# A change to a kernel

A Trainium2 kernel in raw Bass. Each change is traced through the code before it is run; then its result is given, and at the end why.

## The inputs

From the reference program:

~~~python
kernel_name = 'mk_seq_postln_d1_jaxref_r4_fd86f1'
_drawn_inputs = setup_inputs
def setup_inputs(seed: int=0):
    np.random.seed(seed)
    _w = jnp.asarray
    def _L0_attn_setup():
        import math
        import jax, jax.numpy as jnp
        import numpy as np
        N_HEADS = 16
        D_EMBED = 256
        key = jax.random.key(seed)
        ks = jax.random.split(key, 5)
        b, l, d = (2, 512, D_EMBED)
        return {'x': jax.random.normal(ks[0], (b, l, d), dtype=jnp.float32), 'w_in': jax.random.normal(ks[1], (3 * d, d), dtype=jnp.float32) * 0.02, 'b_in': jax.random.normal(ks[2], (3 * d,), dtype=jnp.float32) * 0.02, 'w_out': jax.random.normal(ks[3], (d, d), dtype=jnp.float32) * 0.02, 'b_out': jax.random.normal(ks[4], (d,), dtype=jnp.float32) * 0.02}
    _L0_attn_in = _L0_attn_setup()
    def _L0_ffn_setup():
        import jax, jax.numpy as jnp
        import numpy as np
        N_HEAD = 16
        N_ACTIVE = 4
        D_MODEL = 256
        D_ATTN = 64
        B = 4
        S = 512
        key = jax.random.key(seed)
        ks = jax.random.split(key, 6)
        sc = 1.0 / np.sqrt(D_MODEL).astype(np.float32)
        return {'x': jax.random.normal(ks[0], (B, S, D_MODEL), jnp.float32), 'Wq': jax.random.normal(ks[1], (D_MODEL, N_HEAD * D_ATTN), jnp.float32) * sc, 'bq': jnp.zeros((N_HEAD * D_ATTN,), jnp.float32), 'Wk': jax.random.normal(ks[2], (D_MODEL, N_HEAD * D_ATTN), jnp.float32) * sc, 'bk': jnp.zeros((N_HEAD * D_ATTN,), jnp.float32), 'Wv': jax.random.normal(ks[3], (D_MODEL, N_HEAD * D_ATTN), jnp.float32) * sc, 'bv': jnp.zeros((N_HEAD * D_ATTN,), jnp.float32), 'Wr': jax.random.normal(ks[4], (D_MODEL, N_HEAD), jnp.float32) * sc, 'br': jnp.zeros((N_HEAD,), jnp.float32), 'Wo': jax.random.normal(ks[5], (N_ACTIVE * D_ATTN, D_MODEL), jnp.float32) * (1.0 / np.sqrt(N_ACTIVE * D_ATTN).astype(np.float32)), 'bo': jnp.zeros((D_MODEL,), jnp.float32)}
    _L0_ffn_in = _L0_ffn_setup()
    _d = {'L0_attn_x': _L0_attn_in['x'], 'L0_attn_w_in': _L0_attn_in['w_in'], 'L0_attn_b_in': _L0_attn_in['b_in'], 'L0_attn_w_out': _L0_attn_in['w_out'], 'L0_attn_b_out': _L0_attn_in['b_out'], 'L0_ffn_Wq': _L0_ffn_in['Wq'], 'L0_ffn_bq': _L0_ffn_in['bq'], 'L0_ffn_Wk': _L0_ffn_in['Wk'], 'L0_ffn_bk': _L0_ffn_in['bk'], 'L0_ffn_Wv': _L0_ffn_in['Wv'], 'L0_ffn_bv': _L0_ffn_in['bv'], 'L0_ffn_Wr': _L0_ffn_in['Wr'], 'L0_ffn_br': _L0_ffn_in['br'], 'L0_ffn_Wo': _L0_ffn_in['Wo'], 'L0_ffn_bo': _L0_ffn_in['bo']}
    _x0 = _d['L0_attn_x']
    _d['L0_attn_x'] = jax.random.normal(jax.random.fold_in(jax.random.key(seed), 1), (4, 2048, 256), dtype=_x0.dtype)
    del _x0
    return _d
def setup_inputs(seed=0):
    import zlib
    import numpy as np
    out = dict(_drawn_inputs(seed))
    spreads = {'L0_ffn_bq': (0.0, 0.8),
     'L0_ffn_bk': (0.0, 0.8),
     'L0_ffn_bv': (0.0, 0.1),
     'L0_ffn_br': (0.0, 0.1),
     'L0_ffn_bo': (0.0, 0.1)}
    factors = {'L0_attn_b_in': 5.613}
    for name, (base, spread) in spreads.items():
        noise = np.random.default_rng([zlib.crc32(name.encode()), seed]).standard_normal(out[name].shape)
        drawn = base * np.exp(spread * noise) if base else spread * noise
        out[name] = jnp.asarray(drawn.astype(out[name].dtype))
    for name, factor in factors.items():
        out[name] = (out[name] * factor).astype(out[name].dtype)
    return out
~~~

## The kernel

This version passes the check below. Parts that the changes do not touch are left out, as marked.

~~~python
import concourse.bass as bass
from concourse import mybir
from collections import defaultdict
from contextlib import ExitStack
F32 = mybir.dt.float32
BF16 = mybir.dt.bfloat16
U32 = mybir.dt.uint32
I32 = mybir.dt.int32
ALU = mybir.AluOpType
ACT = mybir.ActivationFunctionType
AX = mybir.AxisListType
P = 128
B, L, D = 4, 2048, 256
NT = L // P
KC = D // P
CH = 512
NCH = L // CH
TPC = CH // P
AH, AD = 16, D // 16
GH = P // AD
FH, FD = 4, 64
NR = 16
LV = 3
Q_LEVEL = (0, 0, 0, 1, 1, 2)
K_LEVEL = (0, 1, 2, 0, 1, 0)
SK = len(Q_LEVEL) * AD
TILE = 1024
HALF = L // TILE
EPS = 1e-5
PAIRS = FH // 2
GROUPS = PAIRS * NCH
STEPS = L // P
P_SLOTS = 5
DVE_ADDS = (9, 11, 13, 15)
DVE_READS = (DVE_ADDS[0] - 1,) + DVE_ADDS
A_TILES = AH * NT * HALF
HEAD_TILES = NT * HALF
ROWS = AH * NT
ROW_SLOTS = 3
LOWS = 4
CHUNK_ROW = [ROWS - NT + (c + 1) * TPC - 1 for c in range(NCH)]
CHUNK_LAST = [A_TILES - HEAD_TILES + (c + 1) * TPC * HALF - 1 for c in range(NCH)]
RING = 8
BURST = 4
BURSTS = STEPS // BURST
AHEAD = 32
EARLY = 8
ROUNDS = {0: "TSSTSTSTVVVV", 12: "AASTAASTSATASTAAAVVAAVAV", 16: "STAASTAASTAASTAAAVAVAAVAAVAA"}
LEAD = "SAAAASAAAASAAAASAAAATTTTVVVV"
HALVES = ("VP", "FV", "OP", "FO")
PARTS = {"QP": 2, "KP": 2, "FK": 2, "FQ": 2, "VP": 4, "FV": 4, "OP": 4, "FO": 4, "D": 2}
GAP = 0.6
URGENT = ("M", "J", "AT", "OT", "OP", "OPh", "X1", "RT")
PATIENT = {k: 20 for k in ("QP", "KP", "VP", "XT", "FK", "FQ", "FV", "OP", "FO", "OT", "X1", "D", "R", "RT")}
PATIENT.update({"FK": 30, "FQ": 30})
NEAR = 12
def tile_of(j):
    hd, k = divmod(j, HEAD_TILES)
    return hd, k // 4 * 2 + k % 2, k % 4 // 2
def work_lists():
    main, late, scores, products, inputs, tiles, seam = [], [], [], [], [], [], []
    def place(units, start, span):
        return [(start + span * i / len(units), u) for i, u in enumerate(units)]
    chunks = range(NCH)
    first = [("XT", 0, 0)]
    for c in chunks:
        first += [("QP", 0, 0, c)] + [("XT", 0, c + 1)] * (c + 1 < NCH) + [("KP", 0, 0, c)]
    inputs += place(first, -3, 1)
    rest = [u for c in chunks for u in (("QP", 0, 1, c), ("KP", 0, 1, c), ("VP", 0, c))]
    for b in range(1, B):
        for c in chunks:
            rest += [("XT", b, c)] + [(kind, b, h, c) for h in range(2) for kind in ("QP", "KP")] + [("VP", b, c)]
    inputs += place(rest, -0.97, 0.9)
    tiles += place([("A", 0, j) for j in range(A_TILES)], -1, 1)
    near = AHEAD / A_TILES
    rounds = GROUPS * STEPS // BURST
    behind = STEPS // BURST
    def spot_of(r, part):
        b, k = divmod(r, rounds)
        if b == B:
            return B + (k + part) / rounds
        return b + near + (1 - near) * (k + part) / rounds
    for b in range(B):
        if b + 1 < B:
            tiles += place([("A", b + 1, j) for j in range(AHEAD)], b, near)
        later = [u for c in range(NCH) for u in (("FK", b, 1, c), ("FV", b, c))] + [("FQ", b, 1, 0)]
        late += [(spot_of(b * rounds + behind * (i + 1) / len(later), 0.0), u) for i, u in enumerate(later)]
        main += [(spot_of(b * rounds + behind * g - behind / 2, 0), ("FQ", b, g % PAIRS, g // PAIRS)) for g in range(2, GROUPS)]
    given = [AHEAD] * B
    for r in range(B * rounds + behind):
        b, k = divmod(r, rounds)
        if r < behind or b == B - 1 and k < behind:
            spots = LEAD
        elif b + 1 < B:
            spots = ROUNDS[16 if A_TILES - given[b] > 12 * (rounds - k) - EARLY else 12]
        else:
            spots = ROUNDS[0]
        take = {"S": r * BURST, "T": r * BURST - STEPS, "V": r * BURST - STEPS}
        for i, kind in enumerate(spots):
            spot = spot_of(r, i / len(spots))
            if kind == "A":
                if b + 1 < B and given[b] < A_TILES:
                    tiles.append((spot, ("A", b + 1, given[b])))
                    given[b] += 1
                continue
            n = take[kind]
            take[kind] += 1
            if not 0 <= n < B * GROUPS * STEPS:
                continue
            at, step = divmod(n, STEPS)
            if kind != "S" and b == B - 1 and k < behind:
                spot = b + near * (k + i / len(spots)) / behind
            elif kind == "S" and b == B - 1:
                lead = STEPS + BURST
                m = n - b * GROUPS * STEPS
                spot = spot_of(r - 1, i / len(spots)) if m >= lead else spot_of(b * rounds, behind * m / lead)
            unit = (kind, at // GROUPS, at % GROUPS, step)
            (products if kind == "V" else scores).append((spot, unit))
            if kind == "T" and step == 0:
                main += [(spot, (m,) + unit[1:3]) for m in ("M", "BC")[:1 + (unit[1] == B - 1)]]
            if kind == "V" and at:
                was = ((at - 1) // GROUPS, (at - 1) % GROUPS)
                main += [(spot, ("D",) + was)] * (step == 3) + [(spot, ("R",) + was)] * (step == 6)
                if at // GROUPS + 1 < B:
                    main += [(spot, ("FO", was[0], was[1] // PAIRS))] * (step == 9 and was[1] % PAIRS == 1)
                else:
                    main += [(spot, ("FO",) + divmod((at - 2) // PAIRS, NCH))] * (step == 2 and at % PAIRS == 1)
    for b in range(B - 1):
        tiles += [(b + 0.9999, ("A", b + 1, j)) for j in range(given[b], A_TILES)]
    spot_a = {t[1:]: spot for spot, t in tiles}
    for b in range(B):
        done = [spot_a[b, j] for j in CHUNK_LAST]
        seam += [(done[c], (kind, b, c)) for c, kind in ((0, "OT"), (0, "OP"), (0, "X1"), (1, "OT"), (1, "OP"))]
        seam += [(done[c], (kind, b, c)) for c, kind in ((2, "OT"), (2, "OP"), (1, "X1"))]
        rest = [("OT", b, 3), ("OP", b, 3), ("X1", b, 2), ("X1", b, 3), ("RT", b)]
        rest += [("FK", b, 0, c) for c in range(NCH)] + [("FQ", b, 0, 0)]
        seam += place(rest, max(b, done[3]), near)
    main += [(B + 0.99, ("D", B - 1, GROUPS - 1)), (B + 0.99, ("R", B - 1, GROUPS - 1)), (B + 0.99, ("FO", B - 1, NCH - 1))]
    for units in (main, late, scores, products, tiles):
        units.sort(key=lambda entry: entry[0])
    for units in (main, late, inputs, seam):
        whole, units[:] = list(units), []
        for spot, t in whole:
            parts = PARTS.get(t[0], 1)
            units += [(spot + i * GAP / A_TILES, ("part", i) + t if i + 1 < parts else t) for i in range(parts)]
    return [main, scores, products, inputs, tiles, late, seam]
def plan():
    lists = work_lists()
    engine, cost, needs, banks_of, reader, extra = {}, {}, {}, {}, {}, {}
    def unit(name, us, after, late=0.0):
        engine[name], cost[name], needs[name], extra[name] = name[0], us, list(after), late
    def fill(tag, us, banks, after, read_by):
        parts = PARTS.get(tag[0], 1)
        for i in range(parts):
            name = ("PE",) + (("part", i) if i + 1 < parts else ()) + tag
            unit(name, us / parts, after if i == 0 else [])
            banks_of[name] = 0
            if tag[0] in HALVES and i % 2 == 0:
                banks_of[name] = 1
                reader[name] = read_by if i else read_by[:1] + (tag[0] + "h",) + tag[1:]
            elif i == 0:
                banks_of[name], reader[name] = banks, read_by
    pe = lambda *t: ("PE",) + t
    act = lambda *t: ("ACT",) + t
    dve = lambda *t: ("DVE",) + t
    pool = lambda *t: ("POOL",) + t
    sp = lambda *t: ("SP",) + t
    nm = lambda k, b, c: ((dve if k == "OP" and (c + 1 == NCH or b + 1 == B and c) or k == "FO" and b + 1 == B else pool)("NM", k, b, c))
    r_done = lambda b, g: (pool if b + 1 < B else dve)("R", b, g)
    y_done = lambda k, b, c: pool("YA", k, b, c) if b + 1 < B else dve(k, b, c)
    jobs = [t for at, t in lists[3] if t[0] == "XT"]
    norms = []
    for b in range(B):
        norms += [("OP", b, 0)] + [("FO", b - 1, 2)] * (b > 0) + [("OP", b, c) for c in range(1, NCH)]
        norms += [("FO", b - 1, 3)] * (b > 0) + [("FO", b, 0), ("FO", b, 1)]
    norms += [("FO", B - 1, 2), ("FO", B - 1, 3)]
    for i, job in enumerate(jobs):
        b, c = job[1:]
        unit(sp("LX", b, c), 0.6, [pe(*jobs[i - 2])] if i >= 2 else [], 3.0 if i >= 2 else 9.0)
        fill(job, 1.07, 2, [sp("LX", b, c)], act(*job))
        free = []
        if b:
            free = [pe(k, b - 1, h, c) for k in ("QP", "KP") for h in range(2)] + [pe("VP", b - 1, c)]
        unit(act(*job), 1.02, [pe(*job)] + free)
        fill(("VP", b, c), 3.72, 2, [act(*job)], act("VP", b, c))
        unit(act("VPh", b, c), 0.6, [pe("part", 1, "VP", b, c)] + ([sp("SV", "VP", *jobs[i - 2][1:])] if i >= 2 else []))
        unit(act("VP", b, c), 0.6, [pe("VP", b, c), act("VPh", b, c)])
        unit(pool("VP", b, c), 2.45, [act("VP", b, c)])
        unit(sp("SV", "VP", b, c), 0.6, [pool("VP", b, c)], 2.5)
        unit(sp("LV", b, c), 0.6, [sp("SV", "VP", b, c)] + ([pe("OT", b - 1, c)] if b else []), 3.0)
    halves = [t[1:] for at, t in lists[3] if t[0] == "QP"]
    for i, half in enumerate(halves):
        for kind, eng in (("QP", act), ("KP", act)):
            t, two = (kind,) + half, (kind,) + halves[i - 2]
            fill(t, 1.85, 1, [act("XT", half[0], half[2])], eng(*t))
            split = dve if kind == "QP" and half[:2] == (0, 0) else pool
            was = dve if kind == "QP" and two[1:3] == (0, 0) else pool
            unit(eng(*t), 0.6, [pe(*t)] + ([was("LV", *two)] if i >= 2 else []))
            unit(split("LV", *t), 3.4 if split is pool else 2.5, [eng(*t)] + ([sp("SV", *two)] if i >= 2 else []))
            unit(sp("SV", *t), 0.6, [split("LV", *t)], 2.5)
    for b in range(B):
        for hd in range(AH):
            k = b * AH + hd - 2
            free = [pe("A", k // AH, (k % AH + 1) * HEAD_TILES - 1)] if k >= 0 else []
            for load, what in (("LQ", "QP"), ("LK", "KP")):
                after = [sp("SV", what, b, hd // GH, c) for c in range(NCH)]
                unit(sp(load, b, hd), 2.9, after + free + ([sp("LK", b, hd - 1)] if hd and load == "LQ" else []), 2.5)
        for j in range(A_TILES):
            fill(("A", b, j), 0.47, 2, [sp("LQ", b, j // HEAD_TILES), sp("LK", b, j // HEAD_TILES)] if j % HEAD_TILES == 0 else [], dve("A", b, j))
            hd, t, half = tile_of(j)
            k = b * ROWS + hd * NT + t
            free = [dve("A", b, j - 2)] if half else [act("A", *divmod(k - ROW_SLOTS, ROWS))] if k >= ROW_SLOTS else []
            unit(dve("A", b, j), 1.17, [pe("A", b, j)] + free)
            if half:
                unit(act("A", b, hd * NT + t), 1.98, [dve("A", b, j)])
        for c in range(NCH):
            join = dve if b + 1 == B and c + 1 == NCH else pool
            unit(dve("J", b, c), 0.6, [act("A", b, CHUNK_ROW[c])] + ([pool("AT", b - 1, c)] if b else []))
            unit(join("AT", b, c), 1.3 if join is dve else 2.2, [dve("J", b, c), sp("LV", b, c)])
            fill(("OT", b, c), 1.07, 2, [join("AT", b, c)], act("OT", b, c))
            unit(act("OT", b, c), 1.02, [pe("OT", b, c)] + ([pe("OP", b, c - 1)] if c else [pe("FO", b - 2, NCH - 1)] if b >= 2 else []))
            fill(("X1", b, c), 1.07, 2, [nm("OP", b, c)], act("X1", b, c))
            free = []
            if b:
                free = [pe(k, b - 1, p, c) for k in ("FK", "FQ") for p in range(PAIRS)] + [pe("FV", b - 1, c), dve("RT", b - 1, 0)]
                free += [pe("FO", b - 1, c)] if c + 1 < NCH else []
            unit(act("X1", b, c), 1.5, [pe("X1", b, c)] + free)
        unit(dve("RT", b, 0), 0.2, [act("X1", b, NCH - 1)])
        fill(("RT", b), 0.3, 1, [dve("RT", b, 0)], dve("RT", b, 1))
        unit(dve("RT", b, 1), 0.6, [pe("RT", b)])
        unit(act("RT", b), 0.5, [dve("RT", b, 1)])
        unit(dve("RT", b, 2), 2.5, [act("RT", b)])
        for part in range(3):
            unit(sp("LW", b, part), 4.3, [dve("RT", b, 2)], 2.5)
        for c in range(NCH):
            for p in range(PAIRS):
                free = [pe("T", b - 1, GROUPS - PAIRS + p, c * TPC + TPC - 1)] if b else []
                fill(("FK", b, p, c), 1.9, 1, [sp("LW", b, p)] + free, act("FK", b, p, c))
                unit(act("FK", b, p, c), 0.69, [pe("FK", b, p, c)])
                fill(("FQ", b, p, c), 1.9, 1, [sp("LW", b, p)], act("FQ", b, p, c))
                unit(act("FQ", b, p, c), 0.6, [pe("FQ", b, p, c)])
            free = [pe("V", b - 1, GROUPS - 1, c * TPC + TPC - 1)] if b else []
            fill(("FV", b, c), 3.72, 2, [sp("LW", b, 2)] + free, act("FV", b, c))
            unit(act("FVh", b, c), 0.6, [pe("part", 1, "FV", b, c)])
            unit(act("FV", b, c), 0.6, [pe("FV", b, c), act("FVh", b, c)])
            unit(pool("FV", b, c), 2.45, [act("FV", b, c)])
        for g in range(GROUPS):
            p, c = g % PAIRS, g // PAIRS
            one, two = [(k // GROUPS, k % GROUPS) if k >= 0 else None for k in (b * GROUPS + g - 1, b * GROUPS + g - 2)]
            for n in range(STEPS):
                t, at = (b, g, n), (b * GROUPS + g) * STEPS + n
                fill(("S",) + t, 0.86, 2, [act("FK", b, p, n % NCH), act("FQ", b, p, c)], dve("S", *t))
                unit(dve("S", *t), 1.165, [pe("S", *t)] + ([dve("M", *two)] if two and n == 0 else []))
                if b + 1 < B:
                    fill(("T",) + t, 1.17, 2, [act("M", b, g)] if n == 0 else [], act("T", *t))
                else:
                    fill(("T",) + t, 0.86, 2, [], dve("C", *t))
                after = [pe("T", *t)]
                if at >= P_SLOTS:
                    og, on = divmod(at - P_SLOTS, STEPS)
                    old = (og // GROUPS, og % GROUPS)
                    adder = dve("E", *old, max(on, DVE_ADDS[0])) if og + 1 == B * GROUPS and on in DVE_READS else None
                    after += [pe("V", *old, on), adder or pool("T", *old, max(on, 1))]
                if b + 1 == B:
                    unit(dve("C", *t), 1.2, after + [act("BC", b, g)])
                    after = [dve("C", *t)]
                unit(act("T", *t), 1.0, after)
                last = b * GROUPS + g + 1 == B * GROUPS
                if last and n in DVE_ADDS:
                    unit(dve("E", *t), 1.2, [act("T", *t), act("T", b, g, n - 1)] + ([pe("D", *one)] if n == DVE_ADDS[0] else []))
                elif n and not (last and n + 1 == DVE_ADDS[0]):
                    after = [act("T", *t), act("T", b, g, n - 1)]
                    unit(pool("T", *t), 2.34, after + ([pe("D", *two)] if two and n == 1 else []))
                unit(pe("V", *t), 0.89, [act("T", b, g, n - n % BURST + BURST - 1 if b + 1 < B else n | 1), pool("FV", b, n // TPC)])
                burst = BURST if b + 1 < B else STEPS
                banks_of[pe("V", *t)] = 1 if n % burst == 0 else 0
                if n % burst == 0:
                    reader[pe("V", *t)] = act("V", b, g, n // burst)
            unit(dve("M", b, g), 0.3, [dve("S", b, g, n) for n in range(STEPS)] + ([pool("M", *two)] if two else []))
            unit(pool("M", b, g), 1.0, [dve("M", b, g)] + ([pe("M", *one)] if one else []))
            fill(("M", b, g), 0.4, 1, [pool("M", b, g)], act("M", b, g))
            unit(act("M", b, g), 0.6, [pe("M", b, g)] + ([pe("T", *two, STEPS - 1)] if two else []))
            if b + 1 == B:
                fill(("BC", b, g), 0.6, 2, [act("M", b, g)], act("BC", b, g))
                unit(act("BC", b, g), 1.0, [pe("BC", b, g)] + ([dve("C", *two, STEPS - 1)] if two and two[0] == b else []))
                unit(act("V", b, g, 0), 0.5, [pe("V", b, g, STEPS - 1)] + ([r_done(*two)] if two else []))
            for q in range(BURSTS if b + 1 < B else 0):
                free = []
                if q == 0:
                    free = [r_done(*two)] if two else []
                else:
                    k = (b * GROUPS + g) * (BURSTS - 1) + q - 1 - 2
                    if k >= 0:
                        free = [pool("V", k // (BURSTS - 1) // GROUPS, k // (BURSTS - 1) % GROUPS, k % (BURSTS - 1) + 1)]
                unit(act("V", b, g, q), 0.5, [pe("V", b, g, q * BURST + BURST - 1)] + free)
                if q:
                    unit(pool("V", b, g, q), 1.2, [act("V", b, g, q), act("V", b, g, 0)])
            last = [n for n in range(1, STEPS) if pool("T", b, g, n) in engine][-1:]
            sums = [pool("T", b, g, last[0])] + ([dve("E", b, g, DVE_ADDS[-1])] if b * GROUPS + g + 1 == B * GROUPS else [])
            fill(("D", b, g), 1.85 * len(sums), 1, sums, dve("D", b, g))
            unit(dve("D", b, g), 0.2, [pe("D", b, g)] + ([pool("D", *one)] if one else []))
            unit(pool("D", b, g), 0.6, [dve("D", b, g)] + ([pe("R", *one)] if one else []))
            fill(("R", b, g), 0.75, 1, [pool("D", b, g)], (act if b + 1 < B else dve)("R", b, g))
            free = [pe("OP", b + 1, NCH - 1)] if b + 1 < B and c + 1 == NCH else []
# ... lines 305 to 347 left out
    def arrive(n, now):
        nonlocal queued
        if n[0] == "PE":
            pe_ready.add(n)
        else:
            ready[n[0]].append((n[1] not in URGENT and n[2] != "OP", now, rank[n], n))
            queued += n[0] == "DVE"
    def pick(count):
        pairs = [(i, i + 1) for i in range(0, RING - 1, 2)]
        if count == 2:
            whole = [q for q in pairs if free.issuperset(q)]
            whole += [(i, i + 1) for i in range(1, RING - 1, 2) if free.issuperset((i, i + 1))]
            return whole[0] if whole else None
        odd = [i for i in range(RING - 1, -1, -1) if i in free and not any(i in q and free.issuperset(q) for q in pairs)]
        return (odd or sorted(free))[:1]
    def start(n, now, us):
        running[n[0]] = n
        order[n[0]].append(n)
        events.append((now + us, 0, rank[n], n))
# ... lines 367 to 370 left out
    while True:
        if "PE" not in running:
            best = None
            for i, units in enumerate(lists):
                if at[i] < len(units):
                    spot, t = units[at[i]]
                    n = ("PE",) + t
                    if n in pe_ready and (not banks_of[n] or pick(banks_of[n])):
                        key = spot
                        if best is None or key < best[0]:
                            best = (key, i, n)
            kind = best and best[2][3 if best[2][1] == "part" else 1]
            if not queued and kind in PATIENT and at[4] < len(tiles):
                spot, t = tiles[at[4]]
                if pe(*t) in pe_ready and pick(2) and spot < best[0] + PATIENT[kind] / A_TILES:
                    best = (spot, 4, pe(*t))
            if best:
# ... lines 388 to 427 left out
def build(nc, x, w_in, b_in, w_out, b_out, wq, bq, wk, bk, wv, bv, wr, br, wo, bo, out):
    ctx = ExitStack()
    with ctx:
        sb = lambda name, shape, dt=F32: ctx.enter_context(nc.sbuf_tensor(name, shape, dt))
        sem = lambda name: ctx.enter_context(nc.semaphore(name))
        ctx.enter_context(nc.allow_non_contiguous_dma(reason="bias columns"))
        x1_dram = nc.dram_tensor("x1_rows", [B * NT, P, D], F32).ap()
        qk_dram = nc.dram_tensor("qk_levels", [B, 2, 2, LV, P, L], BF16).ap()
        v_dram = nc.dram_tensor("v_rows", [B, NCH, P, TPC * D], F32).ap()
# ... lines 437 to 471 left out
        def foT(c):
            return oT[:, :, :] if c + 1 == NCH else x1T[:, :, c * CH:(c + 1) * CH]
# ... lines 474 to 494 left out
        xT = flat(fq[:, :, :]).rearrange("p (s c n) -> p s c n", s=NCH, c=KC)
        levels = flat(fk[:, :, :])[:, 0:6 * CH].bitcast(BF16).rearrange("p (i s v n) -> p i s v n", i=2, s=2, v=LV)
        rest_pool = flat(fk[:, :, :])[:, 6 * CH:7 * CH]
        rest_dve = flat(fk[:, :, :])[:, 7 * CH:8 * CH]
# ... lines 499 to 507 left out
        ps = ctx.enter_context(nc.psum_tensor("ps", [P, 8, CH], F32))
        bank = lambda n: ps[:, n, :]
        def two_banks(at):
            return ps[:, at[0]:at[1] + 1:at[1] - at[0], :]
# ... lines 512 to 524 left out
        total_ready, att_ready = sem("total_ready"), sem("att_ready")
        o_ready, oT_ready = sem("o_ready"), sem("oT_ready")
        res_in = [sem("res_in_even"), sem("res_in_odd")]
        res_ready, y_half, y_ready, bn_ready = sem("res_ready"), sem("y_half"), sem("y_ready"), sem("bn_ready")
# ... lines 529 to 545 left out
        N_CONST = 5
        HEAD_DMAS = 12
        LEVEL_STEPS = 4
        BN_STEPS = 3
        NEWTON_STEPS = 5
        ROUTE_STEPS = 11
        QK_DMAS, V_DMAS = 4 * FH // PAIRS, 2 * FH
        order, held, freed, again, planned = plan()
        def filling(n):
            if n[1] == "part":
                return (n[3] + "h",) + n[4:] if n[3] in HALVES and n[2] == 1 else None
            return n[1:] if n in held and n[1] != "V" else None
# ... lines 558 to 574 left out
        for what in ("QP", "KP"):
            assert halves == [n[3:] for n in order["SP"] if n[1:3] == ("SV", what)]
            assert halves == [n[3:] for e in ("DVE", "POOL") for n in order[e] if n[1:3] == ("LV", what)]
        assert jobs == [n[1:] for n in order["ACT"] if n[1] == "XT"]
        assert [t[1:] for t in jobs] == [n[2:] for e in ("ACT", "POOL") for n in order[e] if n[1] == "VP"][:len(jobs)]
# ... lines 580 to 583 left out
        tile_no = lambda b, j: nth["DVE", "A", b, j]
# ... lines 585 to 602 left out
        read_by = {("ACT", "XT"): xT_ready, ("ACT", "KP"): k32_ready, ("DVE", "A"): min_ready, ("ACT", "OT"): oT_ready,
                   ("ACT", "X1"): x1T_ready, ("ACT", "FK"): fk_ready, ("ACT", "T"): probs_ready, ("ACT", "M"): frows_ready, ("ACT", "V"): part_ready,
                   ("ACT", "BC"): bc_ready, ("DVE", "C"): less_max,
                   ("ACT", "VPh"): v_half, ("ACT", "VP"): v_copied, ("ACT", "QP"): q32_ready, ("ACT", "FQ"): fq_ready, ("ACT", "FVh"): vals_half, ("ACT", "FV"): vals_copied,
                   ("DVE", "S"): smax_ready, ("DVE", "D"): frec_ready, ("DVE", "R"): foT_ready, ("ACT", "R"): r_copied}
        block = ctx.enter_context(nc.Block())
        @block.sync
        def _(sp):
# ... lines 611 to 615 left out
            def load_x(b, c):
                i = job_no[b, c]
                if i >= 2:
                    sp.wait_ge(filled, fill_no[jobs[i - 2]])
                sp.dma_start(x_rows[:, i % 2, :, :], x_chunks[b, c]).then_inc(x_in[i % 2], 16)
# ... lines 621 to 629 left out
            for n in order["SP"]:
# ... lines 631 to 634 left out
                elif kind == "SV" and at[0] == "VP":
# ... lines 636 to 638 left out
                    sp.dma_start(v_dram[b, c], v_new[:, i % 2, :, :].rearrange("p t d -> p (t d)")).then_inc(v_out[i % 2], 16)
                elif kind == "LV":
                    b, c = at
                    i = job_no[b, c]
# ... lines 643 to 665 left out
                elif kind == "LR":
                    what, b, c = at
                    i = norm_no[at]
                    if i >= 2:
                        old = norms[i - 2]
                        if old[1] + 1 < B:
                            sp.wait_ge(y_added, nth["POOL", "YA", *old])
                        else:
                            sp.wait_ge(y_ready, i - 1)
                    if what == "FO":
                        j = norm_no["OP", b, c]
                        sp.wait_ge(y_out[j % 2], (j // 2 + 1) * 16)
                    sp.dma_start(res[:, i % 2, :, :], (x_chunks if what == "OP" else x1_chunks)[b, c]
                                 ).then_inc(res_in[i % 2], 16)
                elif kind == "SY":
                    what, b, c = at
                    i = norm_no[at]
                    sp.wait_ge(n_ready[i % 2], i // 2 + 1)
                    sp.dma_start((x1_chunks if what == "OP" else out_chunks)[b, c], y[:, i % 2, :, :]
                                 ).then_inc(y_out[i % 2], 16)
                else:
                    b, part = at
                    cols = lambda w, i: w[:, bass.ds(i * FD, FD)].rearrange("(c p) n -> p c n", p=P)
                    if part == 0:
                        sp.wait_ge(rt, (b + 1) * ROUTE_STEPS)
                        if b:
                            sp.wait_ge(fk_ready, b * PAIRS * NCH)
                            sp.wait_ge(fq_ready, b * PAIRS * NCH)
                            sp.wait_ge(fv_ready, b * NCH)
                        heads = [sp.value_load(head_i[0:1, h:h + 1], min_val=0, max_val=NR - 1) for h in range(FH)]
                    if part < PAIRS:
                        for s, (w, bias) in ((1, (wk, bk)), (0, (wq, bq))):
                            for h in range(2 * part, 2 * part + 2):
                                half = (h % 2) * FD
                                sp.dma_start(wqk_sel[:, :, s, h * FD:(h + 1) * FD], cols(w, heads[h])
                                             ).then_inc(wqk_in[part], 16)
                                sp.dma_start(bqk_sel[half:half + FD, s, part:part + 1],
                                             bias[bass.ds(heads[h] * FD, FD)].rearrange("(p a) -> p a", a=1)
                                             ).then_inc(wqk_in[part], 16)
                    else:
                        for h, i in enumerate(heads):
                            sp.dma_start(wv_sel[:, :, h * FD:(h + 1) * FD], cols(wv, i)).then_inc(wv_in, 16)
                            sp.dma_start(bv_sel[:, h * FD:(h + 1) * FD],
                                         bv[bass.ds(i * FD, FD)].partition_broadcast(P)).then_inc(wv_in, 16)
            for i in range(2):
                sp.wait_ge(y_out[i], len(norms) // 2 * 16)
        def split_levels(eng, what, i, w32, rest, steps, done):
            level = lambda lv: levels[:, i % 2, what, lv, :]
            eng.wait_ge(done, i + 1)
            if i >= 2:
                eng.wait_ge(levels_out[what][i % 2], i // 2 * 16)
            if i:
                eng.wait_ge(steps, i * LEVEL_STEPS)
            eng.tensor_copy(level(0), w32).then_inc(steps, 1)
            eng.wait_ge(steps, i * LEVEL_STEPS + 1)
            eng.tensor_tensor(rest, w32, level(0), ALU.subtract).then_inc(steps, 1)
            eng.wait_ge(steps, i * LEVEL_STEPS + 2)
            eng.tensor_copy(level(1), rest).then_inc(steps, 1)
            eng.wait_ge(steps, i * LEVEL_STEPS + 3)
            eng.tensor_tensor(level(2), rest, level(1), ALU.subtract).then_inc(steps, 1)
        def scale_rows(eng, i, steps):
            s, done = i % 2, nth_norm[i] * NEWTON_STEPS
            r, v, n = rstd[:, s, :], var[:, s, :], newt[:, s, :]
            eng.wait_ge(bn_ready, (i + 1) * BN_STEPS)
            eng.tensor_scalar(v, mv[:, s, :, 1], EPS, None, ALU.add).then_inc(steps, 1)
            eng.wait_ge(rstd_ready, i + 1)
            eng.tensor_tensor(n, r, r, ALU.mult).then_inc(steps, 1)
            eng.wait_ge(steps, done + 2)
            eng.tensor_tensor(n, n, v, ALU.mult).then_inc(steps, 1)
            eng.wait_ge(steps, done + 3)
            eng.tensor_scalar(n, n, -0.5, 1.5, ALU.mult, ALU.add).then_inc(steps, 1)
            eng.wait_ge(steps, done + 4)
            eng.tensor_tensor(r, r, n, ALU.mult).then_inc(steps, 1)
            eng.wait_ge(steps, done + 5)
            for t in range(TPC):
                last = eng.tensor_scalar(y[:, s, t, :], y[:, s, t, :], mv[:, s, t, 0:1], rstd[:, s, t:t + 1],
                                         ALU.subtract, ALU.mult)
            last.then_inc(n_ready[s], 1)
        def chunk_sums(b, c):
            return esum[:, b % 2, c * TPC:(c + 1) * TPC, :].rearrange("p t a -> p (t a)")
        def chunk_att(c):
            return att[:, c * TPC:(c + 1) * TPC, :].rearrange("p t a -> p (t a)")
        def weigh_rows(eng, b, c):
            rows = vrows[:, c * TPC:(c + 1) * TPC, :].rearrange("p t (h i) -> p t h i", h=AH)
            eng.wait_ge(total_ready, b * NCH + c + 1)
            eng.tensor_tensor(chunk_att(c), chunk_att(c), chunk_sums(b, c), ALU.mult
                              ).then_inc(att_ready, 1)
            eng.wait_ge(att_ready, b * NCH + c + 1)
            eng.wait_ge(v_in[c], (b + 1) * 16)
            eng.tensor_tensor(rows, rows, att[:, c * TPC:(c + 1) * TPC, :].unsqueeze(3).to_broadcast(
                [P, TPC, AH, AD]), ALU.mult).then_inc(o_ready, 1)
        @block.gpsimd
        def _(pool):
            pool.memset(ident[:, :], 0.0).then_inc(const_made, 1)
            pool.memset(one[:, :], 1.0).then_inc(const_made, 1)
            pool.memset(eps[:, :], EPS).then_inc(const_made, 1)
            pool.memset(ones[:, :], 1.0).then_inc(const_made, 1)
            pool.memset(minus16[:, :], -1.0).then_inc(const_made, 1)
            pool.memset(flevels[:, :, :, :], 0.0).then_inc(const_made, 1)
            pool.wait_ge(const_made, 6)
            pool.affine_select(out=ident[:, :], in_=ident[:, :], compare_op=ALU.not_equal, fill=1.0, base=0,
                               pattern=[[-1, P]], channel_multiplier=1).then_inc(const_made, 1)
            pool.wait_ge(const_made, 7)
            pool.tensor_copy(ident16[:, :], ident[:, :]).then_inc(const_made, 1)
            for n in order["POOL"]:
                kind, at = n[1], n[2:]
                if kind == "LV":
                    what, b, h, c = at
                    i = half_no[b, h, c]
                    if what == "QP":
                        split_levels(pool, 0, i, q32[:, i % 2, :], rest_pool, q_split, q32_ready)
                    else:
                        split_levels(pool, 1, i, k32[:, i % 2, :], rest_pool, k_split, k32_ready)
                elif kind == "AT":
                    weigh_rows(pool, *at)
                elif kind == "RB":
                    i = norm_no[at]
                    bias = b_out_rows if at[0] == "OP" else bo_rows
                    pool.wait_ge(const_in, 16 * N_CONST)
                    pool.wait_ge(res_in[i % 2], (i // 2 + 1) * 16)
                    pool.tensor_tensor(res[:, i % 2, :, :], res[:, i % 2, :, :],
                                       bias[:, :].unsqueeze(1).to_broadcast([P, TPC, D]), ALU.add).then_inc(res_ready, 1)
                elif kind == "NM":
                    scale_rows(pool, norm_no[at], newt_pool)
                elif kind == "YA":
                    i = norm_no[at]
                    pool.wait_ge(res_ready, i + 1)
                    pool.wait_ge(y_half, i + 1)
                    pool.wait_ge(y_ready, i + 1)
                    pool.tensor_tensor(y[:, i % 2, :, :], y[:, i % 2, :, :], res[:, i % 2, :, :], ALU.add).then_inc(y_added, 1)
                elif kind == "VP":
                    i = job_no[at]
                    pool.wait_ge(v_half, i + 1)
                    pool.wait_ge(v_copied, i + 1)
                    pool.wait_ge(wT_read, 5)
                    pool.tensor_tensor(v_new[:, i % 2, :, :], v_new[:, i % 2, :, :],
                                       bv_rows[:, :].unsqueeze(1).to_broadcast([P, TPC, D]), ALU.add).then_inc(v_new_ready, 1)
                elif kind == "FV":
                    b, c = at
                    rows = vals[:, c * TPC:(c + 1) * TPC, :]
                    pool.wait_ge(vals_half, b * NCH + c + 1)
                    pool.wait_ge(vals_copied, b * NCH + c + 1)
                    pool.wait_ge(wv_in, (b + 1) * V_DMAS * 16)
                    pool.tensor_tensor(rows, rows, bv_sel[:, :].unsqueeze(1).to_broadcast([P, TPC, FH * FD]),
                                       ALU.add).then_inc(fv_ready, 1)
                elif kind == "M":
                    b, g = at
                    k = group_no(b, g)
                    level = lambda i: flevels[:, :, :, i]
                    top = fmax[:, g % 2, :, :]
                    pool.wait_ge(fmax_ready, k + 1)
                    if k:
                        pool.wait_ge(filled, fill_no["M", (k - 1) // GROUPS, (k - 1) % GROUPS])
                    pool.tensor_copy(level(0), top).then_inc(flevels_step, 1)
                    pool.wait_ge(flevels_step, k * 3 + 1)
                    pool.tensor_tensor(frest[:, :, :], top, level(0), ALU.subtract).then_inc(flevels_step, 1)
                    pool.wait_ge(flevels_step, k * 3 + 2)
                    pool.tensor_copy(level(1), frest[:, :, :]).then_inc(flevels_step, 1)
                    pool.wait_ge(flevels_step, k * 3 + 3)
                    pool.tensor_tensor(level(2), frest[:, :, :], level(1), ALU.subtract).then_inc(flevels_ready, 1)
                elif kind == "T":
                    b, g, s = at
                    k, slot, before = group_no(b, g), slot_of(b, g, s), slot_of(b, g, max(s, 1) - 1)
                    total = facc[:, g % 2, :]
                    pool.wait_ge(probs_ready, step_no(b, g, s))
                    if s == 1:
                        if k >= 2:
                            pool.wait_ge(filled, fill_no["D", (k - 2) // GROUPS, (k - 2) % GROUPS])
                        pool.tensor_tensor(total, probs[:, before, :], probs[:, slot, :], ALU.add).then_inc(facc_ready, 1)
                    else:
                        pool.wait_ge(facc_ready, nth[n] - 1)
# ... lines 837 to 860 left out
        def _(pe):
# ... lines 862 to 882 left out
            def pieces(kind, piece, count):
                parts = PARTS.get(kind, 1)
                return range(count * piece // parts, count * (piece + 1) // parts)
            def project_rows(kind, piece, banks, rowsT, w):
                for t in pieces(kind, piece, TPC):
                    for cc in range(KC):
                        last = pe.matmul(ps[:, banks[t // 2], (t % 2) * D:(t % 2 + 1) * D],
                                         rowsT[:, cc, t * P:(t + 1) * P], w[:, cc, :],
                                         start=(cc == 0), stop=(cc == KC - 1))
                if (t + 1) % 2 == 0:
                    last.then_inc(filled, 1)
            def transpose_rows(banks, rows):
                for cc in range(KC):
                    for t in range(TPC):
                        last = pe.transpose(ps[:, banks[cc], t * P:(t + 1) * P], rows[:, t, cc * P:(cc + 1) * P],
                                            ident[:, :])
                last.then_inc(filled, 1)
            def project(kind, piece, banks, wT, columns):
                for cc in pieces(kind, piece, KC):
                    last = pe.matmul(bank(banks[0]), wT(cc), columns(cc), start=(cc == 0), stop=(cc == KC - 1))
                if cc == KC - 1:
                    last.then_inc(filled, 1)
            for n in order["PE"]:
# ... lines 906 to 947 left out
                elif kind == "OT":
                    b, c = at
                    pe.wait_ge(o_ready, b * NCH + c + 1)
                    transpose_rows(banks, vrows[:, c * TPC:(c + 1) * TPC, :])
                elif kind == "OP":
# ... lines 953 to 959 left out
                elif kind == "RT":
# ... lines 961 to 966 left out
                    last.then_inc(filled, 1)
                elif kind in ("FK", "FQ"):
                    b, p, c = at
                    s = 1 if kind == "FK" else 0
                    pe.wait_ge(wqk_in[p], (b + 1) * QK_DMAS * 16)
                    project(kind, piece, banks, lambda cc: wqk_sel[:, cc, s, p * P:(p + 1) * P], lambda cc: x1T[:, cc, c * CH:(c + 1) * CH])
# ... lines 973 to 980 left out
                else:
# ... lines 982 to 984 left out
                    if kind == "S":
                        s = at[2]
                        qs, ks = c * CH + s // NCH * P, s % NCH * CH
                        if c == 0 and s < NCH:
                            pe.wait_ge(fk_ready, nth["ACT", "FK", b, pair, s])
                        if s == 0:
                            pe.wait_ge(fq_ready, nth["ACT", "FQ", b, pair, c])
                        for h, rows in two:
                            last = pe.matmul(bank(banks[h]), fq[rows, pair, qs:qs + P], fk[rows, pair, ks:ks + CH],
# ... lines 994 to 1054 left out
        def _(act):
            act.preload_act_table_set("natural_log_exp_and_others")
            act.wait_ge(const_made, 8)
            for n in order["ACT"]:
# ... lines 1059 to 1063 left out
                if kind == "A":
# ... lines 1065 to 1067 left out
                    if b >= 2 and r == 0:
                        act.wait_ge(o_ready, (b - 1) * NCH)
                    k = b * ROWS + r
                    row = scores[:, k % ROW_SLOTS, :]
# ... lines 1072 to 1100 left out
                elif kind == "X1":
                    b, c = at
                    if b:
                        act.wait_ge(filled, max([fill_no[k, b - 1, p, c] for k in ("FK", "FQ") for p in range(PAIRS)]
                                                + [fill_no["FV", b - 1, c]]))
                        if c + 1 < NCH:
# ... lines 1107 to 1112 left out
                elif kind == "RT":
                    b, = at
                    act.wait_ge(rt, b * ROUTE_STEPS + 3)
                    act.activation(route[:, NR:2 * NR], route[:, 0:NR], ACT.Exp, bias=route[:, 48:49],
                                   accum_out=route[:, 49:50]).then_inc(rt_e, 1)
                elif kind == "FK":
                    b, p, c = at
                    act.wait_ge(wqk_in[p], (b + 1) * QK_DMAS * 16)
# ... lines 1121 to 1126 left out
                    act.activation(fk[:, p, c * CH:(c + 1) * CH], bank(banks[0]), ACT.Identity,
                                   bias=bqk_sel[:, 1, p:p + 1]).then_inc(fk_ready, 1)
                elif kind == "FQ":
                    b, p, c = at
                    act.wait_ge(wqk_in[p], (b + 1) * QK_DMAS * 16)
# ... lines 1132 to 1223 left out
        def _(dve):
# ... lines 1225 to 1246 left out
            def row_stats(i, half):
                s = i % 2
                for r in (2 * half, 2 * half + 1):
                    last = dve.bn_stats(st[:, s, r, :], y[:, s, r, :])
                last.then_inc(bn_ready, 1)
                if half:
                    dve.wait_ge(bn_ready, i * BN_STEPS + 2)
                    for r in range(TPC):
                        last = dve.bn_aggr(mv[:, s, r, :], st[:, s, r, :])
                    last.then_inc(bn_ready, 1)
# ... lines 1257 to 1276 left out
            for n in order["DVE"]:
# ... lines 1278 to 1282 left out
                if kind == "A":
# ... lines 1284 to 1294 left out
                    dve.tensor_scalar(scores[:, k % ROW_SLOTS, half * TILE:(half + 1) * TILE].rearrange("p (a n) -> p a n", a=2),
                                      two_banks(banks), 1.0, first if half else None, ALU.mult, ALU.min,
                                      accum_out=lowest if half else first).then_inc(min_ready, 1)
                elif kind == "LV":
                    i = half_no[at[1:]]
                    split_levels(dve, 0, i, q32[:, i % 2, :], rest_dve, q_split, q32_ready)
                elif kind == "J":
                    b, c = at
                    dve.wait_ge(exp_done, max(row_no(k) for k in range(b * ROWS, b * ROWS + CHUNK_ROW[c] + 1)))
                    if b:
                        dve.wait_ge(o_ready, (b - 1) * NCH + c + 1)
                    dve.reciprocal(chunk_att(c), chunk_sums(b, c)).then_inc(total_ready, 1)
                elif kind == "AT":
                    weigh_rows(dve, *at)
                elif kind in ("OPh", "FOh"):
# ... lines 1310 to 1396 left out
_INS = ["x", "w_in", "b_in", "w_out", "b_out"]
_ALL = ["L0_attn_" + n for n in _INS] + ["L0_ffn_" + n for n in
                                         ("Wq", "bq", "Wk", "bk", "Wv", "bv", "Wr", "br", "Wo", "bo")]
def kernel(**inputs):
# ... lines 1401 to 1406 left out
    for name in _ALL:
        a = _np.ascontiguousarray(inputs[name])
        arrays[f"in_{name}"] = a
        args.append(nc.dram_tensor(f"in_{name}", a.shape, _mybir.dt.from_np(a.dtype), kind="ExternalInput").ap())
    out = nc.dram_tensor("out_rows", (B, L, D), _mybir.dt.float32, kind="ExternalOutput").ap()
# ... lines 1412 to 1415 left out
~~~

## The check

Each version is built for the chip and then run in the instruction-level simulator with its race detector on. The run must end, and the outputs must be finite and agree with the reference within bounds. A version can fail by a data race, a semaphore race, a deadlock, NaN or inf, wrong values, a read of memory that it has not written, or a refusal by the build. The simulator fills memory that was never written with NaN and refuses most reads of bytes that still belong to an earlier tile.

## Change 1, to the kernel above

~~~diff
--- before.py
+++ after.py
@@ -52,7 +52,7 @@
 GAP = 0.6
 URGENT = ("M", "J", "AT", "OT", "OP", "OPh", "X1", "RT")
 PATIENT = {k: 20 for k in ("QP", "KP", "VP", "XT", "FK", "FQ", "FV", "OP", "FO", "OT", "X1", "D", "R", "RT")}
-PATIENT.update({"FK": 30, "FQ": 30})
+PATIENT.update({"FK": 30, "FQ": 30, "V": 6})
 NEAR = 12
 def tile_of(j):
     hd, k = divmod(j, HEAD_TILES)
~~~

### Trace

1. One hunk: `PATIENT.update({"FK": 30, "FQ": 30})` becomes `PATIENT.update({"FK": 30, "FQ": 30, "V": 6})`. It adds key `"V"` to the dictionary that the planner reads when it chooses the next PE unit. No buffer, bank, semaphore or shape is named directly; the order lists from `plan()` may change, and with them bank assignments and counts derived from them.

2. Where is `PATIENT` read? In `if not queued and kind in PATIENT and at[4] < len(tiles)`, inside the planner loop. With best kind "V", no DVE work queued, the next A tile ready and two banks free, the choice becomes `(spot, 4, pe(*t))` if `spot < best[0] + 6 / A_TILES`. A_TILES = 16*16*2 = 512, so the window is 6/512 = 0.0117 of a batch. An A tile may thus precede a V step.

3. Is the replaced pick legal for banks? The guard demands `pick(2)`, which returns a pair or None, and `fill(("A", b, j), 0.47, 2, ...)` holds two banks. The tile is in `pe_ready`, so its planned needs are done. This is the same substitution already applied to other kinds.

4. V's accumulation spans several units. `banks_of[pe("V", *t)] = 1 if n % burst == 0 else 0`. For b < 3, burst = 4: step 0 takes a bank, steps 1, 2, 3 use it, and `act("V", b, g, q)` reads after step 3. Can an A tile between step 1 and step 2 damage the sum? The V bank stays out of `free` until its reader runs; A takes other banks from `pick(2)`. A matmul clears has_written only over its own 2 KiB bank and written quadrants, as the Trainium skill's PSUM page states. So interleaving in another bank leaves the partial sum intact. Other lists already interleave there: ROUNDS holds "VAAVAV".

5. Does splitting VP, FV or OP units matter, whose `part` names shift index? `kind` is computed by `best[2][3 if best[2][1] == "part" else 1]`; V has no PARTS entry, so its kind is "V" at index 1. A has none either, so `pe(*t)` has the right name. No mismatch arises.

6. Could the planner stall? A delayed V holds its bank longer and its probability slot longer. P_SLOTS = 5, and `after += [pe("V", *old, on), ...]` makes T's ACT work wait. Each diversion consumes one A tile from a finite list of at most 512 per batch, and a diverted tile needs a free pair; its reader `dve("A", b, j)` waits on `dve("A", b, j - 2)` or `act("A", ...)` of an older row. Does any A chain depend on the delayed V? `act("A")` depends on dve A alone in the plan; DVE A readers need nothing of V. A tiles drain, so V becomes best again. On batch 3, burst = 16, the A list is already exhausted: tiles for b+1 = 4 do not exist, so nothing changes there except through earlier timing.

7. Could the emitted order deadlock though the plan does not? Engine orders come from simulated start times in which needs finished first, so the planned sequence is a topological order of the modeled needs. Real waits include ones outside the printed needs, for example `act.wait_ge(o_ready, (b - 1) * NCH)` at the first row for b >= 2: for b = 2 this is o_ready 4, the batch 0 chunks, whose AT precede batch 0's RT. A moved V does not pass batch 0's AT. `dve.wait_ge(o_ready, (b - 1) * NCH + c + 1)` in J is carried by `pool("AT", b - 1, c)`.

8. Do semaphore counts survive a reorder? They are drawn from the order: `fill_no[...]`, `nth[...]`, `tile_no = lambda b, j: nth["DVE", "A", b, j]`, `row_no`. `levels_out` and `n_ready` are tied to job order. `filled` is incremented by PE alone in PE order; matmuls complete in program order on that engine, so the count stays meaningful.

9. Asserted order: `assert halves == [...]` on SV and LV and `assert jobs == [...]` on XT. Can timing shifts break one? PE takes QP and KP from one list in order. The two-engine LV comparison lists DVE entries before POOL; DVE has only h = 0, b = 0 QP, and those jobs are placed from -3 to -2, before V begins. Ready queues for ACT, POOL and SP use priority, arrival and rank; a slip between QP and KP does not enter each separate comparison. Norm order needs OP/FO to follow `norms`: for b = 1, OP 0, FO(0,2), OP 1. FO(b-1,2) comes from `main` after a V-related spot, and OP from `seam`.

10. Could delayed V push FO(b-1,2) behind OP(b,1)? The window is six tiles, about 6 * 1.17 = 7 us, and `norms` chain needs lie in lines 305 to 347, left out. The visible seam spots are gated by A tiles, and pulling A earlier relative to V moves OT/OP(b,1) slightly earlier. Whether a plan dependency pins it is in the omitted lines; no printed line shows a break.

11. Weighing: no memory access or operand is new. The riskiest element is an A tile entering amid an open V accumulation, closed by `pick(2)` with the V bank held. The remaining risk is a planner stall or an order assertion, which no printed line establishes. The forecast is a pass with a changed schedule.

Verdict before the run: it passes the check (chance of passing: 85 in 100).

### Result

The version failed with a semaphore race.

~~~text
SemaphoreRace: DVE (I-35384) increments semaphore 133:att_ready from 15 to 16 and is not ordered after Pool (I-4973)'s wait for it >= 15, which can be met by Pool (I-4971) (incremented it to 15) and also by this update: on hardware the wait may pass after either.
~~~

## Trying a fix

DVE (I-35384) raises att_ready from 15 to 16 unordered after Pool (I-4973)'s wait for 15, whose counted increment is Pool (I-4971)'s. In `weigh_rows`, 15 is batch 3, chunk 2 on Pool and 16 is chunk 3, where `join` is `dve`. That DVE call first waits for `total_ready` 16, raised by DVE's own `J`, which never waits for chunk 2's `AT`. The `"V": 6` entry moved A tiles; likely chunk 3's `AT` formerly followed DVE work that depended on chunk 2. DVE must wait for Pool's chunk 2. A wait for att_ready 15 would leave the same slip on `o_ready`, which PE's `OT` awaits at 15; waiting for `o_ready` 15 orders both. The planner needs the same edge.

~~~diff
--- before.py
+++ after.py
@@ -217,5 +217,5 @@
             join = dve if b + 1 == B and c + 1 == NCH else pool
             unit(dve("J", b, c), 0.6, [act("A", b, CHUNK_ROW[c])] + ([pool("AT", b - 1, c)] if b else []))
-            unit(join("AT", b, c), 1.3 if join is dve else 2.2, [dve("J", b, c), sp("LV", b, c)])
+            unit(join("AT", b, c), 1.3 if join is dve else 2.2, [dve("J", b, c), sp("LV", b, c)] + ([pool("AT", b, c - 1)] if join is dve else []))
             fill(("OT", b, c), 1.07, 2, [join("AT", b, c)], act("OT", b, c))
             unit(act("OT", b, c), 1.02, [pe("OT", b, c)] + ([pe("OP", b, c - 1)] if c else [pe("FO", b - 2, NCH - 1)] if b >= 2 else []))
@@ -1306,4 +1306,5 @@
                     dve.reciprocal(chunk_att(c), chunk_sums(b, c)).then_inc(total_ready, 1)
                 elif kind == "AT":
+                    dve.wait_ge(o_ready, at[0] * NCH + at[1])
                     weigh_rows(dve, *at)
                 elif kind in ("OPh", "FOh"):
~~~

Pool raises `o_ready` to 15 after its wait for att_ready 15, so DVE's increments to 16 on both semaphores come after the counted ones. The new planner need places Pool's `AT` first, so the added wait should not close a cycle. Counts do not change. The remaining risk is that the altered schedule exposes another ordering that only timing supplied, perhaps in a left-out line; a pass is still likelier. Chance of passing: 83 in 100.

The patched version passed the check.

The pass agrees with the cause that the message reports: the added wait supplies the order that was missing. The patch cures the fault on `att_ready` and orders `o_ready` too, though it was not run on a chip. DVE's last `AT` gives up any overlap with Pool's chunk 2; the `"V": 6` entry stays. The planner hunk was not tested alone, so its need is unproven. The entry's only printed use is to let an A tile go before a V step. Which DVE work formerly held chunk 3's `AT` back is a guess: no printed order shows it.

## Why change 1 failed

For a wait for at least a count, an uncounted increment is safe when ordered after the wait or the counted increments. Before the change, likely only the planned order supplied this.

On a chip (not run), DVE's second multiply could raise `o_ready` to 15 early, releasing PE's OT(3,2) onto unfinished `vrows`. For Pool's wait alone, the Trainium skill's GPSIMD page describes staleness across different cores; its harm is unsettled.

The trace in hindsight. Step 8 went wrong. It asked whether counts survive a reorder, but examined mainly `filled`, "incremented by PE alone", and did not ask which semaphores two engines increment. `att_ready` and `o_ready` in `weigh_rows` are such semaphores. Their counts are the fixed `b * NCH + c + 1`, so the step's "They are drawn from the order" is false for them, and the `join` line shows the engine change between counts 15 and 16.

Step 7's point on `o_ready` in J holds but does not reach the handover: for the last chunk the value is 2*4+3+1 = 12, which says nothing about Pool's AT(3,2). The plan's needs, `[dve("J", b, c), sp("LV", b, c)]`, also omit the previous AT. No printed wait or need ordered the handover, so it could rest on the schedule, which the change alters. The printed part could not prove that this plan would expose the gap, but it justified far less confidence.

Step 6's "nothing changes there except through earlier timing" named the exception and did not follow it: the tiles of batch 3 are placed mostly during batch 2, so earlier timing can move AT(3,2) and AT(3,3) against other work. Step 11 was therefore wrong to reduce the remaining risk to "a planner stall or an order assertion": a semaphore race from a new order was left out. The patched version supplies the missing order by a wait.

To carry over. When a change alters a generated schedule, list each semaphore whose increments come from more than one engine or from DMAs in flight together. For each wait on it, check that every increment the wait does not count is ordered after the wait or after the increments that it counts. Where only the old plan gave that order, a new plan may take it away.
